# A change to a kernel

A Trainium2 kernel in raw Bass. Each change is traced through the code before it is run; then its result is given, and at the end why.

## The inputs

From the reference program:

~~~python
kernel_name = 'mk_prb_d1_jaxref_r4_4993da'
_drawn_inputs = setup_inputs
def setup_inputs(seed: int=0):
    np.random.seed(seed)
    _w = jnp.asarray
    def _L0_attn_setup():
        import jax, jax.numpy as jnp
        import numpy as np
        EMBED_DIM = 256
        NUM_HEADS = 16
        HEAD_DIM = EMBED_DIM // NUM_HEADS
        LN_EPS = 1e-05
        def _layernorm(x, g, b):
            mu = jnp.mean(x, axis=-1, keepdims=True)
            var = jnp.mean(jnp.square(x - mu), axis=-1, keepdims=True)
            return (x - mu) * jax.lax.rsqrt(var + LN_EPS) * g + b
        key = jax.random.key(seed)
        ks = jax.random.split(key, 5)
        N, L, C = (32, 577, EMBED_DIM)
        x = jax.random.normal(ks[0], (N, L, C), dtype=jnp.float32)
        ln1_g = jnp.ones((C,), dtype=jnp.float32)
        ln1_b = jnp.zeros((C,), dtype=jnp.float32)
        w_in = jax.random.normal(ks[1], (3 * C, C), dtype=jnp.float32) * C ** (-0.5)
        b_in = jax.random.normal(ks[2], (3 * C,), dtype=jnp.float32) * 0.02
        w_out = jax.random.normal(ks[3], (C, C), dtype=jnp.float32) * C ** (-0.5)
        b_out = jax.random.normal(ks[4], (C,), dtype=jnp.float32) * 0.02
        return {'x': x, 'ln1_g': ln1_g, 'ln1_b': ln1_b, 'w_in': w_in, 'b_in': b_in, 'w_out': w_out, 'b_out': b_out}
    _L0_attn_in = _L0_attn_setup()
    def _L0_ffn_setup():
        import jax, jax.numpy as jnp
        import numpy as np
        EMB = 256
        FF = 4 * EMB
        def _ternary(w):
            scale = jnp.maximum(jnp.mean(jnp.abs(w)), 1e-08)
            w_t = jnp.clip(jnp.round(w / scale), -1.0, 1.0)
            return w + jax.lax.stop_gradient(w_t - w)
        key = jax.random.key(seed)
        kx, k1, k2, kb1, kb2 = jax.random.split(key, 5)
        x = jax.random.normal(kx, (4, 512, EMB), dtype=jnp.float32)
        lim1 = 1.0 / np.sqrt(EMB)
        lim2 = 1.0 / np.sqrt(FF)
        W1 = jax.random.uniform(k1, (FF, EMB), jnp.float32, -lim1, lim1)
        b1 = jax.random.uniform(kb1, (FF,), jnp.float32, -lim1, lim1)
        W2 = jax.random.uniform(k2, (EMB, FF), jnp.float32, -lim2, lim2)
        b2 = jax.random.uniform(kb2, (EMB,), jnp.float32, -lim2, lim2)
        return {'x': x, 'W1': W1, 'b1': b1, 'W2': W2, 'b2': b2}
    _L0_ffn_in = _L0_ffn_setup()
    _d = {'L0_attn_x': _L0_attn_in['x'], 'L0_attn_ln1_g': _L0_attn_in['ln1_g'], 'L0_attn_ln1_b': _L0_attn_in['ln1_b'], 'L0_attn_w_in': _L0_attn_in['w_in'], 'L0_attn_b_in': _L0_attn_in['b_in'], 'L0_attn_w_out': _L0_attn_in['w_out'], 'L0_attn_b_out': _L0_attn_in['b_out'], 'L0_ffn_W1': _L0_ffn_in['W1'], 'L0_ffn_b1': _L0_ffn_in['b1'], 'L0_ffn_W2': _L0_ffn_in['W2'], 'L0_ffn_b2': _L0_ffn_in['b2']}
    _x0 = _d['L0_attn_x']
    _d['L0_attn_x'] = jax.random.normal(jax.random.fold_in(jax.random.key(seed), 1), (2, 2048, 256), dtype=_x0.dtype)
    del _x0
    return _d
def setup_inputs(seed=0):
    import zlib
    import numpy as np
    out = dict(_drawn_inputs(seed))
    spreads = {'L0_attn_ln1_g': (1.0, 0.6), 'L0_attn_ln1_b': (0.0, 0.8)}
    factors = {'L0_attn_w_in': 8.0,
     'L0_attn_b_in': 8.0,
     'L0_attn_w_out': 8.0,
     'L0_attn_b_out': 64.0,
     'L0_ffn_b1': 25.32,
     'L0_ffn_b2': 64.0}
    for name, (base, spread) in spreads.items():
        noise = np.random.default_rng([zlib.crc32(name.encode()), seed]).standard_normal(out[name].shape)
        drawn = base * np.exp(spread * noise) if base else spread * noise
        out[name] = jnp.asarray(drawn.astype(out[name].dtype))
    for name, factor in factors.items():
        out[name] = (out[name] * factor).astype(out[name].dtype)
    return out
~~~

## The kernel

This version passes the check below. Parts that the changes do not touch are left out, as marked.

~~~python
from contextlib import ExitStack
import concourse.bass as bass
from concourse import mybir
F32 = mybir.dt.float32
F16 = mybir.dt.float16
I32 = mybir.dt.int32
ALU = mybir.AluOpType
ACT = mybir.ActivationFunctionType
AX = mybir.AxisListType
ds = bass.ds
P = 128
EPS = 1e-5
BANK = 512
ROT = 3
ROWS = 48
KROWS = 50
TILE = 64
TOP = 2.0 ** 12
SHIFT = 2.0 ** 15
EXPONENT = 0x7F800000
XS = 256.0
HTOP = 2.0 ** 14
AHEAD = 2
STEPS = 4
WARM = 16
PERIOD = "BBAPBBAPBBAPBBAP"
def wait(eng, sem, value):
    if not isinstance(value, int) or value > 0:
        eng.wait_ge(sem, value)
def attention_ffn(nc, x, cols, rows, w_qv, w_o, w_1, w_2, ident, out):
    NB, L, C = x.shape
    FF = w_1.shape[1] // (C // P)
    D = 16
    H = C // D
    NH = NB * H
    KC = C // P
    KF = FF // P
    NBLK = L // P
    NCH = L // BANK
    TG = BANK // P
    NT = NB * L // P
    NG = NT // TG
    HC = P // D
    NPER = NBLK // 2
    NA = NBLK * (NCH // 2)
    NE = NBLK * NCH
    W = 2 * BANK
    HALF = BANK // 2
    SCALE = 1.0 / float(D) ** 0.5
    assert NCH == 4 and NB == 2 and NH > 2 * ROT
    x_v = x.rearrange("b (g p t) c -> (b g) p t c", t=TG, p=P)
    out_v = out.rearrange("b (g p t) c -> (b g) p t c", t=TG, p=P)
    q_dram = nc.dram_tensor("q_parts", (2, C, NB * L), F16, kind="Internal").ap()
    o_dram = nc.dram_tensor("o_heads", (NH, NCH, 2 * D, BANK), F32, kind="Internal").ap()
    r_dram = nc.dram_tensor("o_recip", (NH, NCH, BANK), F32, kind="Internal").ap()
    ctx = ExitStack()
    with ctx:
        def sb(name, shape, dt=F32):
            return ctx.enter_context(nc.sbuf_tensor(name, shape, dt))
        def sem(name):
            return ctx.enter_context(nc.semaphore(name))
# ... lines 62 to 67 left out
        w1 = sb("w1", [P, KC * FF])
        w2 = sb("w2", [P, KF * C])
        w1t = sb("w1_ternary", [P, KC, FF], F16)
        w2t = sb("w2_ternary", [P, KF, C], F16)
        idf = sb("ident_f32", [P, P])
        idh = sb("ident_f16", [P, P], F16)
        ones = sb("ones", [P, P])
        col = sb("columns", [P, 3 * KC + KF])
        g_col, b_col, bq_col = (col[:, n * KC:(n + 1) * KC] for n in range(3))
        b1_col = col[:, 3 * KC:3 * KC + KF]
        row = sb("rows", [P, 4, C])
        bq_row, bv_row, bo_row, b2_row = (row[:, n, :] for n in range(4))
        bias_row = sb("bias_row", [P, C])
        wabs = sb("wabs", [P, 2])
        b1abs = sb("b1_abs", [P, KF + 1])
        thr = sb("thr", [P, 2])
        half = sb("half", [P, 2])
# ... lines 85 to 97 left out
        esc = sb("exp_scale", [P, 1])
        hs = sb("hidden_scale", [P, 1])
        hu = sb("hidden_unscale", [P, 1])
        vsc = sb("v_scale", [P, 1])
# ... lines 102 to 132 left out
        qp = sb("q_split", [P, KC, 2, BANK], F16)
        hid = sb("hidden", [P, KF, BANK])
        below = below_sb[:, :, :].rearrange("p i n -> p (i n)")
        scratch = [scr[:, n, :].rearrange("p (k c) -> p k c", k=KC) for n in range(4)]
        absq, absv, wqs, wvs = scratch
        wos, abso = absq, absv
        hp = [w[:, :].bitcast(F16).rearrange("p (f n) -> p f n", f=KF) for w in (w1, w2)]
        resid = sb("resid", [P, NT, C])
        v_all = sb("v_all", [P, NT, C])
# ... lines 142 to 152 left out
        def flat(t):
            return t[:, :, :].rearrange("p a b -> p (a b)")
        def f32(t, n):
            return flat(t).bitcast(F32)[:, n * BANK:(n + 1) * BANK]
# ... lines 157 to 162 left out
        NTILE = NT0 + NCH
        HR = P - D
# ... lines 165 to 167 left out
        r_rest = [f32(t, n)[0:HR, :] for t in (w1t, w2t) for n in range(2)]
        on = [hid[:, n, :].bitcast(F16).rearrange("p (s n) -> p s n", s=2) for n in range(NT0)] + [x1, x2, z1, z2]
        on_rest = [scr[0:HR, n, :].bitcast(F16).rearrange("p (s n) -> p s n", s=2) for n in range(NCH)]
        o_last = [qp[:, k, :, :].rearrange("p s n -> p (s n)").bitcast(F32) for k in range(2)]
        def o_parts(g, k):
            if g < NCH:
                return on[KC * g + k]
            return on_rest[g - NCH] if k else on[NT0 + g - NCH]
        ps = ctx.enter_context(nc.psum_tensor("ps", [P, 8 * BANK], F32))
        def bank(b, n=1):
            return ps[:, b * BANK:(b + n) * BANK]
# ... lines 179 to 190 left out
        py = [bank(2), bank(3)]
# ... lines 192 to 207 left out
        s_wp = sem("weight_scales")
        s_wd = sem("weight_dve")
        s_ln = sem("ln_dve")
        s_rs = sem("ln_pool")
# ... lines 212 to 225 left out
        s_v = sem("v_psum")
        s_vd = sem("v_done")
        s_h = sem("hidden_psum")
        s_g = sem("gelu_done")
        s_h1 = sem("hidden_part1")
        s_h2 = sem("hidden_part2")
        s_f = sem("ffn_psum")
# ... lines 233 to 268 left out
        BETWEEN = (1, 3, 5)
        EARLY = 6
        def tile(c):
            return TILE * (c % 2)
        def a_step(eng, h, v, a):
            pair = pa[a % 2]
            wait(eng, s_r, NA * h + a - 1)
            blk = a // 2
            for j in range(2):
                c = 2 * (a % 2) + j
                r = tile(c)
                mm = eng.matmul(pair[:, j * BANK:(j + 1) * BANK], key[v][r:r + ROWS, blk * P:(blk + 1) * P],
                                qry[v][r:r + ROWS, c * BANK:(c + 1) * BANK], start=True, stop=True)
            mm.then_inc(s_a, 1)
        MAX_AT = 56
        EVAC_AT = 4
        TURNS = NE + 1
        assert ROT * TURNS % len(pb) == 0
        def ring_bank(k, i, last):
            return pb[(TURNS * k + i + (i >= MAX_AT and not last)) % len(pb)]
        def max_bank(k):
            return pb[(TURNS * ((k + ROT - 1) % ROT) + MAX_AT) % len(pb)][:, 0:P // 2].bitcast(F16)
        def max_transpose(eng, h, k):
            eng.wait_ge(s_mp, 2 * h + 2)
            wait(eng, s_e, NE * (h - 1) + MAX_AT - len(pb) + 1)
            eng.transpose(max_bank(k)[0:2 * NBLK, 0:P], max_split[:, :, :].rearrange("p s k -> p (s k)"), idh[:, :]).then_inc(s_mt, 1)
        def pv_half(eng, h, kb, x):
            whole = kb == 0
            if whole and x == 0:
                return
            if x == 0 or whole:
# ... lines 300 to 305 left out
            for c in range(NCH):
                mm = eng.matmul(pv[32 * c:32 * c + 2 * D, c0:c1], vst[:, kb, :],
                                prob[kb % 2][:, c * BANK + c0:c * BANK + c1], start=(kb == 0), stop=(kb == NBLK - 1 and x == 1))
            if x:
                mm.then_inc(s_pv, 1)
# ... lines 311 to 323 left out
        def pe_head(eng, j, k):
            h = j * ROT + k
            first = h == 0
            left = NH - 1 - h
            i, kb, x = 0, -1, 0
            for q in range(NPER):
                steps = iter([(1 if q + AHEAD < NPER else 2, STEPS * ((q + AHEAD) % NPER) + n) for n in range(STEPS)])
                for what in PERIOD:
# ... lines 332 to 336 left out
                    elif what == "P":
                        if kb >= 0:
                            pv_half(eng, h, kb, x)
                        elif not first:
                            pv_half(eng, h - 1, NBLK - 1, x)
                        kb, x = kb + x, 1 - x
# ... lines 343 to 348 left out
        def last_at(n):
            return [m for m in range(NBLK) if min(m // TG * TG + TG + 1 + m % TG, NBLK) == n]
        def last_chunk(eng, i):
            h, v = NH - 1, (NH - 1) % ROT
            kb, c = i % NBLK, i // NBLK
            if i == 0:
                eng.wait_ge(s_mr, 32 * (h + 1))
            eng.wait_ge(s_e, NE * h + i - len(pb) + 1)
            r = tile(i)
            eng.matmul(ring_bank(v, i, True), key[v][r:r + KROWS, kb * P:(kb + 1) * P],
                       qry[v][r:r + KROWS, c * BANK:(c + 1) * BANK], start=True, stop=True).then_inc(s_b, 1)
        def pv_block(eng, n):
            h, c, k0 = NH - 1, n // TG, n % TG * NCH
            eng.wait_ge(s_e, NE * h + NCH * (n + 1))
            if n == 0 or n == 2:
                eng.wait_ge(s_vs, 2 * h + 1 + n // 2)
            if k0 == 0:
                eng.wait_ge(s_o, h + max(0, c - 1))
            for j in range(NCH):
                mm = eng.matmul(pv_last[c % 2][32 * j:32 * j + 2 * D, :], vst[:, k0 + j, :],
                                prob[n % 2][:, j * BANK:(j + 1) * BANK], start=(k0 == 0), stop=(k0 == NBLK - NCH))
            mm.then_inc(s_pv, 1)
        def project(eng, n, j):
# ... lines 372 to 382 left out
            for m, (k, a, b) in enumerate(terms):
                rows = HR if g >= NCH and k else P
                mm = eng.matmul(py[n % 2][:, j * C:(j + 1) * C], o_parts(g, k)[0:rows, a, t * P:(t + 1) * P],
                                wop[0:rows, b, k, :], start=(m == 0), stop=(m == len(terms) - 1))
            if j:
                mm.then_inc(s_y, 1)
        def project_last(eng, m):
            c, t = m // TG, m % TG
            eng.wait_ge(s_o, NH + c)
            if m < 3 * TG:
                wait(eng, s_ld2, m)
            eng.matmul(pl[m][:, 0:C + 1], o_last[c % 2][:, t * P:(t + 1) * P], wl[:, :], start=True, stop=True).then_inc(s_yl, 1)
# ... lines 395 to 414 left out
        NPC = 4
        block = ctx.enter_context(nc.Block())
        @block.sync
        def _(sp):
            def load_x(g):
                sp.dma_start(resid[:, g * TG:(g + 1) * TG, :], x_v[g]).then_inc(s_x[g], 16)
# ... lines 421 to 436 left out
            def store_q(g):
                sp.wait_ge(s_q2, KC * (g + 1))
                for k in range(KC):
                    sp.dma_start(q_dram[:, k * P:(k + 1) * P, g * BANK:(g + 1) * BANK].rearrange("s p n -> p s n"),
                                 qp[:, k, :, :]).then_inc(s_qs, 16)
            def load_head(h, v):
                b, hh = h // H, h % H
                src = q_dram[:, ds(hh * D, D), ds(b * L, L)]
                for r in (0, TILE):
                    sp.dma_start(key[v][r:r + 2 * D, :], src).then_inc(s_ld[v], 16)
                    sp.dma_start(key[v][r + 2 * D:r + 3 * D, :], src[0]).then_inc(s_ld[v], 16)
                    sp.dma_start(qry[v][r:r + 2 * D, :], src[0:1].to_broadcast((2, D, L))).then_inc(s_ld[v], 16)
                    sp.dma_start(qry[v][r + 2 * D:r + 3 * D, :], src[1]).then_inc(s_ld[v], 16)
            def max_rows_in(h, v):
                sp.wait_ge(s_mc, h + 1)
                for r in (0, TILE):
                    sp.dma_start(qry[v][r + ROWS:r + KROWS, :].rearrange("s (k p) -> s k p", p=P), max_rows[:, :]).then_inc(s_mr, 16)
            def store_o(h):
                sp.wait_ge(s_o, h + 1)
                sp.dma_start(o_dram[h].rearrange("c r n -> (c r) n"), o_sb[:, :]).then_inc(s_os, 16)
            for g in range(NG // NB):
                store_q(g)
            sp.wait_ge(s_pad, 16 * (2 * ROT - 1))
            sp.wait_ge(s_qs, 16 * KC * NG // NB)
            for h in range(ROT):
                load_head(h, h)
            for g in range(NG // NB, NG):
                store_q(g)
            sp.wait_ge(s_qs, 16 * KC * NG)
            max_rows_in(0, 0)
            max_rows_in(1, 1)
            def sums_in(n):
                h0, h1 = pieces[n]
                sp.wait_ge(s_os, 16 * h1)
                sp.dma_start(sums[n], o_dram[h0:h1, :, D, :].rearrange("h c n -> (h c) n")).then_inc(s_sl, 16)
            def recip_out(n):
                h0, h1 = pieces[n]
                sp.wait_ge(s_rc, n + 1)
                sp.dma_start(r_dram[h0:h1].rearrange("h c n -> (h c) n"), rsum[n]).then_inc(s_rw, 16)
            def load_pair(j):
                sp.wait_ge(s_rw, 16 if KC * j < NT0 else 32)
                wait(sp, s_on, 3 * 2 * (j - 1))
                for n in range(2 * j, 2 * j + 2):
                    h0, c = (n % KC * HC, n // KC) if n < NT0 else (H, n - NT0)
                    sp.dma_start(o_tile[n % 4], o_dram[h0:h0 + HC, c, 0:D, :]).then_inc(s_ol[j % 2], 16)
                    sp.dma_start(r_tile[n % 4],
                                 r_dram[h0:h0 + HC, c:c + 1, :].to_broadcast((HC, D, BANK))).then_inc(s_ol[j % 2], 16)
            def load_rest(j, t, src):
                sp.dma_start(t, src).then_inc(s_kl[j], 16)
            PIECE_AT = {H + 1: 0, H + HC + 1: 1}
            PAIR_AT = {H + 4 + j: j for j in range(NT0 // 2)}
            PAIR_AT.update({H + HC + 4 + j: NT0 // 2 + j for j in range((NTILE - NT0) // 2)})
            for h in range(1, NH):
                if h + 2 < NH:
                    sp.wait_ge(s_b, NE * h)
                    load_head(h + 2, (h + 2) % ROT)
                store_o(h - 1)
                if h + 1 < NH:
                    max_rows_in(h + 1, (h + 1) % ROT)
                if h in PIECE_AT:
                    sums_in(PIECE_AT[h])
                if h - 2 in PIECE_AT:
                    recip_out(PIECE_AT[h - 2])
                if h in PAIR_AT:
                    load_pair(PAIR_AT[h])
            sums_in(2)
            recip_out(2)
            h0 = H + HC
            for j in range(NCH):
                load_rest(j, o_rest[j], o_dram[h0:NH - 1, j, 0:D, :])
                if j == 0:
                    sp.wait_ge(s_rw, 16 * 3)
                load_rest(j, r_rest[j], r_dram[h0:NH - 1, j:j + 1, :].to_broadcast((NH - 1 - h0, D, BANK)))
            for g in range(NG):
                rows = [(0, TG)] if g + 1 < NG else [(t, t + 1) for t in range(TG)]
                sp.wait_ge(s_yd, 2 * (g + 1))
                for t0, t1 in rows:
                    wait(sp, s_ld2, TG * (g - NCH) + t1 if g >= NCH else 0)
                    sp.dma_start(out_v[g][:, t0:t1, :], resid[:, g * TG + t0:g * TG + t1, :]).then_inc(s_out, 16)
            sp.wait_ge(s_out, 16 * (NG - 1 + TG))
        @block.gpsimd
        def _(pool):
            sets = [(expo[:, :, :], -0.5), (vst[:, :, :], 1.0), (unit[:, :], 1.0 / SHIFT),
                    (key[0][TILE // 2:TILE, :], SHIFT)]
            for n, (dst, value) in enumerate(sets):
                pool.memset(dst, value).then_inc(s_pc, 1)
                pool.wait_ge(s_pc, n + 1)
            pool.memset(wl[:, :], 0.0).then_inc(s_wz, 1)
            def rsqrt(g):
                pool.wait_ge(s_ln, 4 * g + 3)
                pool.tensor_tensor(rstd[:, :, :], veps[:, :, :], expo[:, :, :], ALU.pow).then_inc(s_rs, 1)
            rsqrt(0)
            pool.wait_ge(s_row, 16)
            pool.tensor_tensor(bias_row[:, :], bo_row, b2_row, ALU.add).then_inc(s_row, 1)
            for g in range(1, NG):
                rsqrt(g)
            def add_bias(g):
                pool.wait_ge(s_ra, 2 * (g + 1))
                for t in range(g * TG, (g + 1) * TG):
                    last = pool.tensor_tensor(resid[:, t, :], resid[:, t, :], bias_row[:, :], ALU.add)
                last.then_inc(s_xb, 1)
            def stage(h, n):
                b, hh = h // H, h % H
                k0 = n * NBLK // 2
                pool.tensor_copy(vst[:, k0:k0 + NBLK // 2, 0:D],
                                 v_all[:, ds(b * NBLK + k0, NBLK // 2), ds(hh * D, D)]).then_inc(s_vs, 1)
            def split_max(h):
                pool.wait_ge(s_m, h + 1)
                wait(pool, s_mt, h)
                pool.tensor_tensor(max_split[:, 0, :], neg_max[:, :], unit[:, :], ALU.mult)
                pool.tensor_tensor(max_rest[:, :], neg_max[:, :], unit[:, :], ALU.mult).then_inc(s_mp, 1)
                pool.wait_ge(s_mp, 2 * h + 1)
                pool.tensor_tensor(max_split[:, 1, :], max_rest[:, :], max_split[:, 0, :], ALU.subtract).then_inc(s_mp, 1)
            pool.wait_ge(s_vd, 2 * NG // NB)
            stage(0, 0)
            stage(0, 1)
            split_max(0)
            pool.wait_ge(s_row, 17)
            for g in range(NG):
                add_bias(g)
            pool.wait_ge(s_vd, 2 * NG)
            def normalise(j):
                pool.wait_ge(s_ol[j % 2], 64 * (j // 2 + 1))
                for n in range(2 * j, 2 * j + 2):
                    o = o_tile[n % 4]
                    pool.tensor_tensor(o, o, r_tile[n % 4], ALU.mult).then_inc(s_on, 1)
                    pool.wait_ge(s_on, 3 * n + 1)
                    pool.tensor_copy(on[n][:, 0, :], o).then_inc(s_on, 1)
                    pool.wait_ge(s_on, 3 * n + 2)
                    pool.tensor_tensor(on[n][:, 1, :], o, on[n][:, 0, :], ALU.subtract).then_inc(s_on, 1)
            PAIR_AT = {H + 5 + j: j for j in range(NT0 // 2)}
            PAIR_AT.update({H + HC + 5 + j: NT0 // 2 + j for j in range((NTILE - NT0) // 2)})
            for h in range(1, NH):
                pool.wait_ge(s_pv, NBLK * h - NBLK // 2)
                stage(h, 0)
                split_max(h)
                pool.wait_ge(s_pv, NBLK * h)
                stage(h, 1)
                if h in PAIR_AT:
                    normalise(PAIR_AT[h])
        @block.vector
        def _(dve):
            dve.memset(ones[:, :], 1.0).then_inc(s_c, 1)
            def ternary(j, src, dst):
                n = 4 * j
                dve.wait_ge(s_wp, j + 1)
                dve.tensor_scalar(thr[:, j:j + 1], total[j], 1.0 / (FF * C), 1e-8,
                                  ALU.mult, ALU.max).then_inc(s_wd, 1)
                dve.wait_ge(s_wd, n + 1)
                dve.tensor_scalar(half[:, j:j + 1], thr[:, j:j + 1], 0.5, None, ALU.mult)
                dve.tensor_scalar(nhalf[:, j:j + 1], thr[:, j:j + 1], -0.5, None, ALU.mult).then_inc(s_wd, 1)
                dve.wait_ge(s_wd, n + 2)
                dve.tensor_scalar(below, src[:, :], nhalf[:, j:j + 1], None, ALU.is_lt).then_inc(s_wd, 1)
                dve.wait_ge(s_wd, n + 3)
                dve.scalar_tensor_tensor(out=dst[:, :, :].rearrange("p k n -> p (k n)"), in0=src[:, :],
                                         scalar=half[:, j:j + 1], in1=below, op0=ALU.is_gt,
                                         op1=ALU.subtract).then_inc(s_wd, 1)
            def stats_of(g):
                x = resid[:, g * TG:(g + 1) * TG, :]
                dve.wait_ge(s_x[g], 16)
                for t in range(TG):
                    last = dve.bn_stats(stats[:, t, :], x[:, t, :])
                last.then_inc(s_ln, 1)
                dve.wait_ge(s_ln, 4 * g + 1)
                dve.memset(carrier[:, :], 0.0)
                for t in range(TG):
                    last = dve.bn_aggr(mv[:, t, :], stats[:, t, :])
                last.then_inc(s_ln, 1)
                dve.wait_ge(s_ln, 4 * g + 2)
                wait(dve, s_rs, g)
                dve.tensor_scalar(veps[:, 0, :], mv[:, :, 1], EPS, None, ALU.add)
                dve.tensor_scalar(veps[:, 1, :], mv[:, :, 1], 1.0 + EPS, EPS * EPS, ALU.mult, ALU.add).then_inc(s_ln, 1)
            def norm(g):
                x = resid[:, g * TG:(g + 1) * TG, :]
                wait(dve, s_tr, g)
                dve.wait_ge(s_rs, g + 1)
                for n, dst in enumerate((xn, zn)):
                    for t in range(TG):
                        last = dve.tensor_scalar(dst[:, t, :], x[:, t, :], mv[:, t, 0:1], rstd[:, n, t:t + 1],
                                                 ALU.subtract, ALU.mult)
                last.then_inc(s_ln, 1)
            def second_parts(g):
                dve.wait_ge(s_tr, g + 1)
                if g == 0:
                    z_parts(g)
                for k in range(KC):
                    dve.wait_ge(s_x1, KC * g + k + 1)
                    dve.scalar_tensor_tensor(out=x2[:, k, :], in0=tr_x[k], scalar=XS, in1=x1[:, k, :],
                                             op0=ALU.mult, op1=ALU.subtract).then_inc(s_x2, 1)
                if g:
                    z_parts(g)
            def z_parts(g):
                for k in range(KC):
                    dve.wait_ge(s_z1, KC * g + k + 1)
                    dve.tensor_tensor(z2[:, k, :], tr_z[k], z1[:, k, :], ALU.subtract).then_inc(s_z, 1)
            def q_split(g):
                wait(dve, s_qs, 16 * KC * g)
                for k in range(KC):
                    dve.wait_ge(s_qa, KC * g + k + 1)
                    dve.scalar_tensor_tensor(out=qp[:, k, 1, :], in0=pq[k], scalar=sbq_col[:, k:k + 1], in1=qp[:, k, 0, :],
                                             op0=ALU.add, op1=ALU.subtract).then_inc(s_q2, 1)
            def value(g, j):
                dve.wait_ge(s_v, 2 * g + j + 1)
                dve.tensor_tensor(v_all[:, g * TG + 2 * j:g * TG + 2 * j + 2, :],
                                  pq[j].rearrange("p (t c) -> p t c", c=C), bv2[:, :, :], ALU.add).then_inc(s_vd, 1)
            def add_ffn(g, j):
                r = resid[:, g * TG + 2 * j:g * TG + 2 * j + 2, :]
                dve.wait_ge(s_f, 2 * g + j + 1)
                dve.scalar_tensor_tensor(out=r, in0=pf[j].rearrange("p (t c) -> p t c", c=C), scalar=hu[:, 0:1], in1=r,
                                         op0=ALU.mult, op1=ALU.add).then_inc(s_ra, 1)
            def reach_of_q():
                dve.wait_ge(s_abs, 1)
                dve.tensor_tensor(reach[:, :], gabs[:, :], babs[:, :], ALU.add).then_inc(s_sg, 1)
                dve.wait_ge(s_sg, 1)
                for k in range(KC):
                    dve.tensor_scalar(b_rep[:, k, :], ones[:, :], b_col[:, k:k + 1], None, ALU.mult)
                    last = dve.tensor_scalar(reach_rep[:, k, :], ones[:, :], reach[:, k:k + 1], None, ALU.mult)
                last.then_inc(s_sg, 1)
            def sigma():
# ... lines 656 to 660 left out
                dve.tensor_reduce(bound[:, 0:1], bound_row[:, :], AX.X, ALU.max)
                dve.tensor_scalar(bound[:, 1:2], sum_b1, float(C), None, ALU.add)
                dve.tensor_reduce(bound[:, 2:3], vbound_row[:, :], AX.X, ALU.max).then_inc(s_sg, 1)
                dve.wait_ge(s_sg, 4)
# ... lines 665 to 667 left out
                dve.wait_ge(s_sg, 5)
                dve.tensor_scalar(floor2[:, :].bitcast(I32), bound[:, :].bitcast(I32), EXPONENT, None,
                                  ALU.bitwise_and).then_inc(s_sg, 1)
                dve.wait_ge(s_sg, 6)
                dve.reciprocal(inv2[:, :], floor2[:, :])
                dve.tensor_scalar(hu[:, :], floor2[:, 1:2], 1.0 / HTOP, None, ALU.mult)
                dve.tensor_scalar(vun[:, :], floor2[:, 2:3], 1.0 / HTOP, None, ALU.mult)
                dve.tensor_scalar(unsig[:, :], floor2[:, 0:1], 1.0 / TOP, None, ALU.mult).then_inc(s_sg, 1)
                dve.wait_ge(s_sg, 7)
                dve.tensor_scalar(gq_col[:, :], g_col, inv2[:, 0:1], TOP, ALU.mult, ALU.mult)
                dve.tensor_scalar(gv_col[:, :], g_col, inv2[:, 2:3], HTOP, ALU.mult, ALU.mult)
                dve.tensor_scalar(sbq_col[:, :], bqe_col[:, :], inv2[:, 0:1], TOP, ALU.mult, ALU.mult)
                dve.tensor_scalar(hs[:, :], inv2[:, 1:2], HTOP, None, ALU.mult)
                dve.tensor_scalar(vsc[:, :], inv2[:, 2:3], HTOP, None, ALU.mult)
                dve.tensor_scalar(esc[:, :], unsig[:, :], unsig[:, 0:1], SCALE, ALU.mult, ALU.mult).then_inc(s_sg, 1)
                dve.wait_ge(s_sg, 8)
                for j in range(2):
                    last = dve.tensor_scalar(bv2[:, j, :], bv_sum[:, :], vsc[:, 0:1], None, ALU.mult)
                last.then_inc(s_sg, 1)
            def out_scale():
# ... lines 688 to 691 left out
                dve.wait_ge(s_od, 2)
                dve.tensor_scalar(ofloor[:, :].bitcast(I32), obound[:, :].bitcast(I32), EXPONENT, None,
                                  ALU.bitwise_and).then_inc(s_od, 1)
                dve.wait_ge(s_od, 3)
                dve.reciprocal(oinv[:, :], ofloor[:, :])
                dve.tensor_scalar(yun[:, :], ofloor[:, :], vun[:, 0:1], 1.0 / HTOP, ALU.mult, ALU.mult).then_inc(s_od, 1)
                dve.wait_ge(s_od, 4)
                dve.tensor_scalar(osc[:, :], oinv[:, :], HTOP, None, ALU.mult).then_inc(s_od, 1)
            def results(g, rows=None):
                for i in range(KF // 2):
                    if rows and i:
                        rows(2 if g == NG - 1 else 1)
                    if i == KF // 2 - 1:
                        value(g, 0)
                    dve.wait_ge(s_h1, KF // 2 * g + i + 1)
                    if g == 0 and i == 0:
                        dve.wait_ge(s_wd, 8)
                    dve.scalar_tensor_tensor(out=hp[1][:, 2 * i:2 * i + 2, :], in0=hid[:, 2 * i:2 * i + 2, :],
                                             scalar=hs[:, 0:1], in1=hp[0][:, 2 * i:2 * i + 2, :],
                                             op0=ALU.mult, op1=ALU.subtract).then_inc(s_h2, 1)
            def max_step(h, a):
                if a == 0:
                    wait(dve, s_m, h - 1)
                dve.wait_ge(s_a, NA * h + a + 1)
                dve.tensor_reduce(part_max[h % 2][:, a // 2, a % 2:a % 2 + 1], pa[a % 2], AX.X, ALU.max).then_inc(s_r, 1)
            def split_max(h):
                dve.wait_ge(s_r, NA * (h + 1))
                wait(dve, s_mp, 2 * h)
                dve.tensor_reduce(neg_max[:, :], part_max[h % 2][:, :, :], AX.X, ALU.max, negate=True).then_inc(s_m, 1)
# ... lines 721 to 739 left out
            def first_rows(n):
                for _ in range(n):
                    max_step(*next(steps))
            for g in range(1, NG - 1):
# ... lines 744 to 752 left out
                q_split(g)
                results(g, first_rows if g >= NG // NB else None)
            g = NG - 1
            second_parts(g)
# ... lines 757 to 762 left out
            value(g, 1)
            first = EARLY + 2 * (KF // 2 - 1) + (NG - 1 - NG // NB) * len(BETWEEN)
            first_rows(TG * KF // 4)
            add_ffn(g, 0)
            first_rows(NA - first - TG * KF // 4)
            split_max(0)
            first_rows(2)
            add_ffn(g, 1)
            def recip(n):
                dve.wait_ge(s_sl, 16 * (n + 1))
                dve.reciprocal(rsum[n], sums[n]).then_inc(s_rc, 1)
# ... lines 774 to 781 left out
            def add_y(n, lasts):
                r = resid[:, 2 * n:2 * n + 2, :]
                dve.wait_ge(s_y, n + 1)
                dve.wait_ge(s_xb, n // 2 + 1)
                wait(dve, s_ld2, lasts)
                dve.scalar_tensor_tensor(out=r, in0=py[n % 2].rearrange("p (t c) -> p t c", c=C), scalar=yun[:, 0:1], in1=r,
                                         op0=ALU.mult, op1=ALU.add).then_inc(s_yd, 1)
            def normalise_rest(j):
                o = o_rest[j]
                dve.wait_ge(s_kl[j], 32)
                dve.wait_ge(s_on, 3 * NTILE)
                dve.tensor_tensor(o, o, r_rest[j], ALU.mult).then_inc(s_kp, 1)
                dve.wait_ge(s_kp, 2 * j + 1)
                dve.tensor_copy(on_rest[j][:, 0, :], o).then_inc(s_kp, 1)
                dve.wait_ge(s_kp, 2 * j + 2)
                dve.tensor_tensor(on_rest[j][:, 1, :], o, on_rest[j][:, 0, :], ALU.subtract).then_inc(s_kn, 1)
            def add_last(m, adds):
                dve.wait_ge(s_yl, m + 1)
                dve.reciprocal(r_last[:, m:m + 1], pl[m][:, C:C + 1]).then_inc(s_lr, 1)
                dve.wait_ge(s_lr, m + 1)
                dve.wait_ge(s_yd, adds)
                r = resid[:, NT // NB + m, :]
                dve.scalar_tensor_tensor(out=r, in0=pl[m][:, 0:C], scalar=r_last[:, m:m + 1], in1=r,
                                         op0=ALU.mult, op1=ALU.add).then_inc(s_ld2, 1)
            lasts = 0
            for n in range(NBLK):
                add_y(n, lasts)
                if n == 0:
                    recip(2)
                if NCH <= n < 2 * NCH:
                    normalise_rest(n - NCH)
                for m in last_at(n):
                    add_last(m, n + 1)
                    lasts += 1
            for m in last_at(NBLK):
                add_last(m, NBLK)
        @block.scalar
        def _(act):
            act.dma_start(idf[:, :], ident).then_inc(s_id, 16)
            act.dma_start(col[:, :], cols).then_inc(s_col, 16)
            act.dma_start(w1[:, :], w_1).then_inc(s_w[0], 16)
            act.dma_start(row[:, :, :].rearrange("p n c -> p (n c)"), rows.to_broadcast((P, 4 * C))).then_inc(s_row, 16)
            act.wait_ge(s_c, 1)
            act.activation(ready[:, :], ones[:, 0:1], ACT.Gelu)
            def abs_sum(j, w):
                act.wait_ge(s_w[j], 16)
                act.activation(hid[:, KF // 2 * j:KF // 2 * (j + 1), :].rearrange("p f n -> p (f n)"), w[:, :], ACT.Abs,
                               accum_out=wabs[:, j:j + 1]).then_inc(s_wa, 1)
            act.wait_ge(s_col, 16)
            act.activation(gabs[:, :], g_col, ACT.Abs, scale=float(C) ** 0.5)
            act.activation(babs[:, :], b_col, ACT.Abs)
            act.activation(b1abs[:, 0:KF], b1_col, ACT.Abs, accum_out=b1abs[:, KF:KF + 1]).then_inc(s_abs, 1)
            act.wait_ge(s_wqv, 16)
            act.activation(absq, wq, ACT.Abs)
            act.activation(absv, wv, ACT.Abs).then_inc(s_abs, 1)
            act.wait_ge(s_row, 16)
            act.activation(bv_abs[:, :], bv_row, ACT.Abs)
            act.activation(bq_abs[:, :], bq_row, ACT.Abs).then_inc(s_abs, 1)
            abs_sum(0, w1)
            def scaled(w, col, out, part, s):
                for k in range(KC):
                    act.activation(out[:, k, :], w[:, k, :], ACT.Identity, scale=col[:, k:k + 1]).then_inc(s, 1)
                act.wait_ge(s, KC)
                act.activation(part[:, 0, :, :], out, ACT.Copy).then_inc(s, 1)
            def group(g, first):
                act.wait_ge(s_tr, g + 1)
                wait(act, s_h, KF * g)
                for k in range(KC):
                    act.activation(x1[:, k, :], tr_x[k], ACT.Copy, scale=XS).then_inc(s_x1, 1)
                wait(act, s_v, 2 * g)
                for k in range(KC):
                    act.activation(z1[:, k, :], tr_z[k], ACT.Copy).then_inc(s_z1, 1)
                if first:
                    act.wait_ge(s_sg, 8)
                    scaled(wq, gq_col, wqs, wqp, s_wqs)
                    scaled(wv, gv_col, wvs, wvp, s_wvs)
                    abs_sum(1, w2)
                    act.wait_ge(s_wo, 16)
                    act.activation(abso, wo[:, :, :], ACT.Abs).then_inc(s_oa, 1)
                else:
                    if g == 1:
                        act.wait_ge(s_od, 5)
                        for k in range(KC):
                            act.activation(wos[:, k, :], wo[:, k, :], ACT.Identity, scale=osc[:, 0:1]).then_inc(s_ow, 1)
                        act.wait_ge(s_ow, KC)
                        act.activation(wop[:, 0, :, :], wos, ACT.Copy).then_inc(s_ow, 1)
                    act.wait_ge(s_q2, KC * g)
                    act.wait_ge(s_qs, 16 * KC * g)
                for k in range(KC):
                    act.wait_ge(s_q, KC * g + k + 1)
                    act.activation(qp[:, k, 0, :], pq[k], ACT.Identity, bias=sbq_col[:, k:k + 1]).then_inc(s_qa, 1)
                wait(act, s_h2, KF // 2 * g)
                for f in range(KF):
                    act.wait_ge(s_h, KF * g + f + 1)
                    act.activation(hid[:, f, :], pf[f % 2], ACT.Gelu, scale=1.0 / XS, bias=b1_col[:, f:f + 1]).then_inc(s_g, 1)
                    if f % 2:
                        if first and f == 1:
                            act.wait_ge(s_wd, 4)
                        act.wait_ge(s_g, KF * g + f + 1)
                        act.activation(hp[0][:, f - 1:f + 1, :], hid[:, f - 1:f + 1, :], ACT.Identity,
                                       scale=hs[:, 0:1]).then_inc(s_h1, 1)
            group(0, True)
            for g in range(1, NG):
                group(g, False)
            def evacuate(h):
                act.wait_ge(s_pv, NBLK * (h + 1))
                wait(act, s_os, 16 * h)
                act.activation(o_sb[:, :], pv, ACT.Copy).then_inc(s_o, 1)
            def copy_max(h, k):
                act.wait_ge(s_mt, h + 1)
                wait(act, s_mr, 32 * h)
                act.activation(max_rows[:, :], max_bank(k)[0:2 * NBLK, 0:P], ACT.Copy).then_inc(s_mc, 1)
            def evacuate_last(c):
                act.wait_ge(s_pv, NBLK * (NH - 1) + TG * (c + 1))
                wait(act, s_yl, TG * (c - 1))
                act.activation(o_last[c % 2], pv_last[c % 2], ACT.Copy).then_inc(s_o, 1)
            def head(h, k, first=False, last=False):
                for i in range(NE):
                    kb, c = i // NCH, i % NCH
                    act.wait_ge(s_b, NE * h + i + 1)
                    if c == 0 and not (first and kb < 2):
                        act.wait_ge(s_pv, NBLK * h + kb - 1)
                    act.activation(prob[kb % 2][:, c * BANK:(c + 1) * BANK], ring_bank(k, i, last), ACT.Exp,
                                   scale=exp_scale).then_inc(s_e, 1)
                    if i == EVAC_AT and not first:
                        evacuate(h - 1)
                    if i == MAX_AT - 1 and not last:
                        copy_max(h + 1, (k + 1) % ROT)
                    if last and c == NCH - 1 and kb % TG == 0 and kb:
                        evacuate_last(kb // TG - 1)
            exp_scale = act.alloc_register("exp_scale")
            act.reg_load(exp_scale, esc[0:1, 0:1].bitcast(I32))
            copy_max(0, 0)
            head(0, 0, first=True)
            for h in range(1, NH):
                head(h, h % ROT, last=h == NH - 1)
            evacuate_last(TG - 1)
        @block.tensor
        def _(pe):
            def ffn_down(g, t, between=None):
                for f in range(KF):
                    for i in range(2):
                        mm = pe.matmul(pf[t // 2][:, (t % 2) * C:(t % 2 + 1) * C], hp[i][:, f, t * P:(t + 1) * P],
                                       w2t[:, f, :], start=(f == 0 and i == 0), stop=(f == KF - 1 and i == 1))
                    if f == KF - 1 and t % 2:
                        mm.then_inc(s_f, 1)
                    if between and f % 2:
                        between()
            def abs_total(j):
                pe.wait_ge(s_wa, j + 1)
                pe.matmul(total[j], ones[:, :], wabs[:, j:j + 1], start=True, stop=True).then_inc(s_wp, 1)
            def part_products(out, rows, cols, n):
                terms = [(k, i, j) for k in range(KC) for i, j in ((0, 0), (0, 1), (1, 0))]
                for m, (k, i, j) in enumerate(terms):
                    mm = pe.matmul(out, rows(k, i, j), cols(k, i, j), start=(m == 0), stop=(m == len(terms) - 1))
                return mm
            zp = (z1, z2)
            def values(g, j):
                if g == 0:
                    pe.wait_ge(s_wvp, 1)
                pe.wait_ge(s_q2, KC * g + j + 1)
                for t in range(2 * j, 2 * j + 2):
                    mm = part_products(pq[j][:, (t % 2) * C:(t % 2 + 1) * C],
                                       lambda k, i, n: zp[n][:, k, t * P:(t + 1) * P],
                                       lambda k, i, n: wvp[:, i, k, :], C)
                mm.then_inc(s_v, 1)
            def group(g, between=None, between_down=None):
                pe.wait_ge(s_ln, 4 * g + 4)
                wait(pe, s_z, KC * g)
                wait(pe, s_x2, KC * g)
                if g == 1:
                    pe.wait_ge(s_wd, 5)
                    pe.wait_ge(s_od, 1)
                wait(pe, s_r, max(0, g - NG // NB) * len(BETWEEN))
                for src, dst in ((xn, tr_x), (zn, tr_z)):
                    for k in range(KC):
                        for t in range(TG):
                            mm = pe.transpose(dst[k][:, t * P:(t + 1) * P], src[:, t, k * P:(k + 1) * P], idf[:, :])
                mm.then_inc(s_tr, 1)
                first = g == 0
                if first:
                    abs_total(0)
                    pe.wait_ge(s_wqp, 1)
                    pe.wait_ge(s_sg, 9)
                else:
                    values(g - 1, 1)
                    pe.wait_ge(s_h2, KF // 2 * g)
                    for t in range(TG):
                        ffn_down(g - 1, t, between_down if t >= TG // 2 else None)
                wait(pe, s_vd, 2 * g)
                pe.wait_ge(s_z, KC * (g + 1))
                for o in range(KC):
                    mm = part_products(pq[o], lambda k, i, n: wqp[:, i, k, o * P:(o + 1) * P],
                                       lambda k, i, n: zp[n][:, k, :], BANK)
                    mm.then_inc(s_q, 1)
                if first:
                    pe.wait_ge(s_wd, 4)
                pe.wait_ge(s_x2, KC * (g + 1))
                for f in range(KF):
                    if f < 2:
                        wait(pe, s_ra, 2 * (g - 1) + f + 1)
                    else:
                        pe.wait_ge(s_g, KF * g + f - 1)
                    for k in range(KC):
                        for i, part in enumerate((x1, x2)):
                            mm = pe.matmul(pf[f % 2], w1t[:, k, f * P:(f + 1) * P], part[:, k, :],
                                           start=(k == 0 and i == 0), stop=(k == KC - 1 and i == 1))
                    mm.then_inc(s_h, 1)
                    if first and f == 1:
                        abs_total(1)
                        pe.wait_ge(s_oa, 1)
                        for k in range(KC):
                            mm = pe.matmul(bound_o, ones[:, :], abso[:, k, :], start=(k == 0), stop=(k == KC - 1))
                        mm.then_inc(s_ob, 1)
                    if f == 3:
                        values(g, 0)
                    if between and (f in BETWEEN or (g == NG - 1 and f > 1)):
                        between()
            pe.wait_ge(s_c, 1)
# ... lines 1001 to 1007 left out
            for o in range(KC):
                for k in range(KC):
                    pe.matmul(b_wq[:, o:o + 1], wq[:, k, o * P:(o + 1) * P], b_col[:, k:k + 1], start=(k == 0), stop=(k == KC - 1))
            pe.matmul(sum_b1, ones[:, :], b1abs[:, KF:KF + 1], start=True, stop=True).then_inc(s_qb, 1)
            pe.wait_ge(s_id, 16)
            group(0)
            steps = iter([(0, a) for a in range(NA)] + [(1, a) for a in range(2)])
            def first_a():
                h, a = next(steps, (None, None))
                if h is None:
                    return
                if a == 0:
                    pe.wait_ge(s_ld[h], 128)
                a_step(pe, h, h, a)
            def first_a_early(calls=iter(range(TG * KF // 4))):
                n = next(calls)
                if n == 0:
                    pe.wait_ge(s_z, KC * NG)
                    pe.wait_ge(s_x2, KC * NG)
                if n < EARLY:
                    first_a()
            for g in range(1, NG - 1):
                if g == NG // NB:
                    pe.wait_ge(s_pad, 16 * (2 * ROT - 1))
                group(g, first_a if g >= NG // NB else None)
            group(NG - 1, first_a, first_a_early)
            values(NG - 1, 1)
            pe.wait_ge(s_h2, KF // 2 * NG)
            for t in range(TG):
                ffn_down(NG - 1, t, first_a)
            pe.wait_ge(s_idh, 1)
            pe.wait_ge(s_vd, 2 * NG)
            max_transpose(pe, 0, 0)
            for a in range(2, STEPS * AHEAD):
# ... lines 1042 to 1047 left out
def kernel(L0_attn_x, L0_attn_ln1_g, L0_attn_ln1_b, L0_attn_w_in, L0_attn_b_in, L0_attn_w_out, L0_attn_b_out,
# ... lines 1049 to 1053 left out
    def array(a):
        return np.ascontiguousarray(np.asarray(a))
    def columns(v):
        return array(np.asarray(v).reshape(-1, P).T)
    w_in, b_in = np.asarray(L0_attn_w_in), np.asarray(L0_attn_b_in)
    def by_rows(w):
        return array(np.asarray(w).T.reshape(-1, P, w.shape[0]).transpose(1, 0, 2).reshape(P, -1))
    arrays = {
        "x": array(L0_attn_x),
        "cols": array(np.concatenate([columns(L0_attn_ln1_g), columns(L0_attn_ln1_b), columns(b_in[0:c]), columns(L0_ffn_b1)], axis=1)),
        "rows": array(np.concatenate([b_in[0:c], b_in[2 * c:3 * c], np.asarray(L0_attn_b_out), np.asarray(L0_ffn_b2)])[None, :]),
        "w_qv": array(np.concatenate([by_rows(w_in[0:c]), by_rows(w_in[2 * c:3 * c])], axis=1)), "w_o": by_rows(np.asarray(L0_attn_w_out)),
        "w_1": by_rows(np.asarray(L0_ffn_W1)), "w_2": by_rows(np.asarray(L0_ffn_W2)),
# ... lines 1067 to 1069 left out
    args = [nc.dram_tensor(f"in_{n}", a.shape, mybir.dt.from_np(a.dtype), kind="ExternalInput").ap()
            for n, a in arrays.items()]
    out = nc.dram_tensor("out", tuple(L0_attn_x.shape), F32, kind="ExternalOutput").ap()
# ... lines 1073 to 1076 left out
~~~

## The check

Each version is built for the chip and then run in the instruction-level simulator with its race detector on. The run must end, and the outputs must be finite and agree with the reference within bounds. A version can fail by a data race, a semaphore race, a deadlock, NaN or inf, wrong values, a read of memory that it has not written, or a refusal by the build. The simulator fills memory that was never written with NaN and refuses most reads of bytes that still belong to an earlier tile. The race detector takes semaphore waits and drains, with what follows from them, as order. Queue order serves between TensorE's matmuls and transposes, except in the row-tile case below; on another engine it does not order a compute instruction's write after an earlier compute instruction's read, whatever the distance. It also counts as data races, when nothing orders them, two engines on one PSUM bank and 32-partition quadrant, reads included; two matmuls from different row tiles of one tiling mode into one bank and quadrant; and two Pool instructions in which different Q7 cores both read or both write the same 16 partitions, the cores being counted from each operand's start partition. A wait on an engine's compute instruction covers its earlier compute instructions. Most reads of SBUF or PSUM bytes last written under another tensor's name are refused, padding included.

## Change 1, to the kernel above

~~~diff
--- before.py
+++ after.py
@@ -528,8 +528,13 @@
             rsqrt(0)
             pool.wait_ge(s_row, 16)
             pool.tensor_tensor(bias_row[:, :], bo_row, b2_row, ALU.add).then_inc(s_row, 1)
-            for g in range(1, NG):
-                rsqrt(g)
+            def hidden_part1(g):
+                for i in range(KF // 2):
+                    pool.wait_ge(s_g, KF * g + 2 * i + 2)
+                    if g == 0 and i == 0:
+                        pool.wait_ge(s_wd, 4)
+                    pool.tensor_scalar(hp[0][:, 2 * i:2 * i + 2, :], hid[:, 2 * i:2 * i + 2, :], hs[:, 0:1], None,
+                                       ALU.mult).then_inc(s_h1, 1)
             def add_bias(g):
                 pool.wait_ge(s_ra, 2 * (g + 1))
                 for t in range(g * TG, (g + 1) * TG):
@@ -547,9 +552,14 @@
                 pool.tensor_tensor(max_rest[:, :], neg_max[:, :], unit[:, :], ALU.mult).then_inc(s_mp, 1)
                 pool.wait_ge(s_mp, 2 * h + 1)
                 pool.tensor_tensor(max_split[:, 1, :], max_rest[:, :], max_split[:, 0, :], ALU.subtract).then_inc(s_mp, 1)
-            pool.wait_ge(s_vd, 2 * NG // NB)
-            stage(0, 0)
-            stage(0, 1)
+            for g in range(NG):
+                hidden_part1(g)
+                if g + 1 < NG:
+                    rsqrt(g + 1)
+                if g == NG // NB:
+                    pool.wait_ge(s_vd, 2 * NG // NB)
+                    stage(0, 0)
+                    stage(0, 1)
             split_max(0)
             pool.wait_ge(s_row, 17)
             for g in range(NG):
@@ -874,12 +884,6 @@
                 for f in range(KF):
                     act.wait_ge(s_h, KF * g + f + 1)
                     act.activation(hid[:, f, :], pf[f % 2], ACT.Gelu, scale=1.0 / XS, bias=b1_col[:, f:f + 1]).then_inc(s_g, 1)
-                    if f % 2:
-                        if first and f == 1:
-                            act.wait_ge(s_wd, 4)
-                        act.wait_ge(s_g, KF * g + f + 1)
-                        act.activation(hp[0][:, f - 1:f + 1, :], hid[:, f - 1:f + 1, :], ACT.Identity,
-                                       scale=hs[:, 0:1]).then_inc(s_h1, 1)
             group(0, True)
             for g in range(1, NG):
                 group(g, False)
~~~

### Trace

1. The diff, hunk by hunk.
- Hunk 1 (Pool): the run of `rsqrt(1..NG-1)` is removed from just after `bias_row`. A new `hidden_part1(g)` waits on `s_g` (and on `s_wd` once), reads `hid` and `hs`, writes `hp[0]` (the bytes of `w1` as F16) and increments `s_h1`.
- Hunk 2 (Pool): a loop over g runs `hidden_part1(g)`, then `rsqrt(g + 1)`, with `stage(0, 0)` and `stage(0, 1)` at g = NG // NB.
- Hunk 3 (ACT): the Identity activation into `hp[0]`, its `s_h1` increment, its self-wait on `s_g` and its `s_wd` wait are removed.

2. Sizes: L = 2048, NB = 2, BANK = 512, so NG = 8. KC = 2 and KF = 8. `w1` holds KC*FF = 2048 F32 per partition, which is 4096 F16, or `hp[0]` as [P, 8, 512]. Slices `2*i:2*i+2` for i = 0..3 cover all 8. No buffer grows.

3. Is the new instruction legal on Pool? `pool.tensor_scalar(hp[0][...], hid[...], hs[:, 0:1], None, ALU.mult)` has its operands in `w1`, `hid` and `hs`, all made by `sb`, so SBUF. The Trainium skill bars GpSimd from PSUM, and no PSUM operand appears. Nothing here for the build to refuse on the printed lines.

4. Is `hs` written before Pool reads it? DVE writes it in `sigma`, in the run ended by the increment that `dve.wait_ge(s_sg, 8)` follows. Pool waits on no `s_sg`, but its first wait in `hidden_part1(0)` is `s_g` >= 2, raised by ACT Gelus that follow `act.wait_ge(s_sg, 8)` in group 0. The order follows through ACT.

5. Is `w1` still being read when Pool first writes `hp[0]`? The readers are `abs_sum(0, w1)` on ACT and `ternary(0)` on DVE. The `s_g` >= 2 wait covers ACT's earlier instructions, and `pool.wait_ge(s_wd, 4)` covers all four `ternary(0)` steps. Closed.

6. Is `hp[0]` or `hid` overwritten too early in group g+1? Before its Gelus ACT runs `wait(act, s_h2, KF // 2 * g)`. DVE raises `s_h2` only after `dve.wait_ge(s_h1, ...)`, so Pool's reads of `hid` and DVE's reads of `hp[0]` for the previous group have finished. The PE reads of `hp[0]` in `ffn_down(g - 1)` precede the first-layer matmuls of group g, whose `s_h` ACT awaits before raising the `s_g` that Pool needs. Both are ordered.

7. What did the removed ACT wait on `s_g` also order? `abs_sum(1, w2)` writes `hid[4:8]`, then Gelu f = 4 writes `hid[4]`. PE's `abs_total(1)` at f = 1 waits `s_wa` >= 2, and ACT's Gelu f = 4 waits for an `s_h` raised after it. The order remains. PE's reuse of `pf` still has `s_g`, and `s_h2` through Pool for f = 0 and 1.

8. The count on `s_h1`: Pool gives 4 per group, and DVE awaits `KF // 2 * g + i + 1` = 4g+i+1. Last value 32, as wanted. Pool's `s_g` waits are 8g+2, 8g+4, 8g+6 and 8g+8, the last being 64 = KF*NG. The numbers agree.

9. Now the order on Pool's queue. `rsqrt(g + 1)` stands behind all four trips of `hidden_part1(g)`, the last of which runs `pool.wait_ge(s_g, KF * g + 2 * i + 2)` with i = 3, value 8g+8. So `s_rs` = g+2 can only come after all eight Gelus of group g. The old code let `rsqrt(g + 1)` run as soon as `s_ln` allowed. The question: does any Gelu of group g depend on a DVE instruction that lies behind `norm(g + 1)`?

10. What Gelu f = 7 of group g needs: `act.wait_ge(s_h, KF * g + f + 1)`, so all eight PE products. In PE's `group`, after f = 3, comes `if f == 3: values(g, 0)`, which runs `pe.wait_ge(s_q2, KC * g + j + 1)` with j = 0. PE issues f = 4..7 only after that wait. `s_q2` is raised by DVE's `q_split(g)`. With g = 6: the wait is for 13; `q_split(0..5)` gives 12, so `q_split(6)` is needed.

11. Where does `norm(7)` lie on DVE relative to `q_split(6)`? Lines 744 to 752 of the loop are left out, so the position has to follow from printed lines. The loop `for g in range(1, NG - 1)` ends with `q_split(g)` and `results(g, ...)`. Directly after it come `g = NG - 1` and `second_parts(g)`.
`second_parts(7)` opens with `dve.wait_ge(s_tr, 8)`. PE raises that only after `pe.wait_ge(s_ln, 4 * g + 4)` = 32, the increment that ends `norm(7)`. So `norm(7)` must be issued before `second_parts(7)`.
It cannot lie in `results`: its body calls `value`, the `hp[1]` step and `rows`, and `first_rows` only calls `max_step`, none of which is `norm`. It cannot lie in `q_split` either. Hence `norm(7)` is in the unprinted part of trip 6 or earlier, in either case ahead of `q_split(6)` on DVE.

12. The chain at g = 6, run by hand:
- DVE is at `norm(7)`: `dve.wait_ge(s_rs, g + 1)` wants `s_rs` >= 8.
- Pool gives the eighth in `rsqrt(7)`, which stands behind `hidden_part1(6)`; that waits in the end for `s_g` >= 56.
- ACT raises 56 with Gelu f = 7 of group 6, which wants `s_h` >= 56.
- PE gives products f = 0..3 (`s_h` = 52), then stands in `values(6, 0)` at `s_q2` >= 13.
- DVE gives 13 in `q_split(6)`, behind `norm(7)`.
Pool can do i = 0 and i = 1 (`s_g` up to 52) and then stands at i = 2, wanting 54. No other printed instruction raises `s_rs`, and none but `q_split` raises `s_q2`. The cycle is closed on every schedule.

13. Does it strike earlier? If the unprinted lines hold `norm(g + 1)` in every trip, the same cycle exists at g = 1 with `norm(2)`, and maybe at group 0. The unprinted lines decide only which group stops first; step 11 fixes that group 6 stops at the latest.

14. The remaining places. `stage(0, 0)` and `stage(0, 1)` at g = 4 wait for `s_vd` >= 8, met by the values of groups 0..3. Later Pool writes of `on[n]` into `hid` follow `s_pv` waits, which come after PE's wait on `s_h2` and so after Pool's own reads. These add no earlier fault.

15. Weighing: steps 3 to 8 leave memory, counts and operands in order. Step 12 is a wait cycle DVE → Pool → ACT → PE → DVE, certain whatever the timing. The forecast is that the run stops with all four engines waiting, before attention begins.

Verdict before the run: it deadlocks (chance of passing: 3 in 100).

### Result

The version deadlocked.

~~~text
DeadlockException: Deadlock detected!
simulate(): machine quiescent with 70 timeline(s) still parked — deadlock:
  core 0 I-1327: parked on SemWait { wait: SyncWait { sync_type: semaphore, id: 126, ant_name: Some("ln_pool"), wait_mode: sem_ge_imm, wait_value: Some(3), wait_reg: None }, receive_overhead_ns: 7 }
  core 0 I-4088: parked on SemWait { wait: SyncWait { sync_type: semaphore, id: 143, ant_name: Some("hidden_psum"), wait_mode: sem_ge_imm, wait_value: Some(9), wait_reg: None }, receive_overhead_ns: 8 }
[cut]
~~~

## Trying a fix

Step 13 foresaw this: `ln_pool` >= 3 is DVE's `norm(2)`, `hidden_psum` >= 9 is ACT's first Gelu of group 1; the rest is cut. `rsqrt(g + 1)` must precede `hidden_part1(g)` from g = 1. Group 0 keeps its order, which let `norm(1)` pass.

~~~diff
--- before.py
+++ after.py
@@ -554,7 +554,9 @@
                 pool.tensor_tensor(max_split[:, 1, :], max_rest[:, :], max_split[:, 0, :], ALU.subtract).then_inc(s_mp, 1)
             for g in range(NG):
+                if 0 < g < NG - 1:
+                    rsqrt(g + 1)
                 hidden_part1(g)
-                if g + 1 < NG:
-                    rsqrt(g + 1)
+                if g == 0:
+                    rsqrt(1)
                 if g == NG // NB:
                     pool.wait_ge(s_vd, 2 * NG // NB)
~~~

DVE stood at `norm(2)` while Pool still had group 1's hidden parts ahead, so the statistics that `rsqrt(2)` needs do not depend on those parts; later loop trips have the same body. Each `rsqrt` still runs once and `s_rs` still ends at 8. The risk is an unprinted position in another group, or a race on `hid` or `hp[0]` that the deadlock hid; steps 5 to 8 make that unlikely. Chance of passing: 87 in 100.

The patched version passed the check.

The run confirms that the order now on Pool's queue ends the deadlock; the patched version was not run on a chip. The patch cures the fault and keeps the hidden parts on Pool. `rsqrt(1)` still stands behind `hidden_part1(0)`, which closes no cycle in these runs; no run shows that group 0 needs this order. That "later loop trips have the same body" was a guess at left-out lines.

## Why change 1 failed

The deciding rule comes from the code: each engine takes its waits in program order, so an instruction must not stand behind a wait that depends on it through other engines. Before the change the Identity activations ran on ACT, and `rsqrt(1..)` followed `bias_row` with no hidden work ahead. A chip would hang too: the Trainium skill's page on debugging hangs lists unsatisfiable semaphore waits as a cause.

The trace in hindsight. Step 9 decided it, by asking what `rsqrt(g + 1)` now stands behind; step 11 proved from printed lines that group 6 stops at the latest.

Step 13's "the same cycle exists at g = 1" has the right group and engines, but the run stopped at an earlier PE wait than `s_q2`. The run stopped with `s_h` at 8, before product f = 0 of group 1, so PE cannot have been at the `s_q2` wait after f = 3. ACT had passed its `s_q` waits, so PE's `s_vd` and `s_z` waits were met, and `second_parts(1)` raises `s_x2` before `s_z`. What remains is `wait(pe, s_ra, 2 * (g - 1) + f + 1)` = 1, and PE had already issued the `ffn_down` products that raise `s_f` for it, so `add_ffn(0, 0)` must lie behind the parked DVE wait; its call is left out.

Step 12's "PE gives products f = 0..3 (`s_h` = 52)" describes a group never reached, and it overlooks the `s_ra` waits ahead of f = 0 and f = 1. The result settles the group that step 13 left open, since that step leaned on left-out lines 744 to 752.

To carry over. When work is moved to another engine's in-order queue, check for each instruction now standing behind it whether the moved work's waits depend, through the other engines, on that instruction. Test the earliest loop trip too, and every wait of the other engines there, not only a later one.
